# A change to a kernel

A Trainium2 kernel in raw Bass. Each change is traced through the code before it is run; then its result is given, and at the end why.

## The inputs

From the reference program:

~~~python
kernel_name = 'mk_hybrid_d1_jaxref_r8_09f96b'
~~~

The reference program's inputs, by name, type and shape:

~~~text
L0_attn_a_x: float32 [4, 256, 256]
L0_attn_a_w_dq: float32 [192, 256]
L0_attn_a_w_uq: float32 [256, 192]
L0_attn_a_w_dkv: float32 [64, 256]
L0_attn_a_w_uk: float32 [256, 64]
L0_attn_a_w_uv: float32 [256, 64]
L0_attn_a_w_qr: float32 [1024, 192]
L0_attn_a_w_kr: float32 [1024, 256]
L0_attn_a_w_out: float32 [256, 256]
L0_attn_b_Wq: float32 [256, 256]
L0_attn_b_Wk: float32 [256, 64]
L0_attn_b_Wv: float32 [256, 64]
L0_attn_b_Wo: float32 [256, 256]
L0_ffn_router_w: float32 [8, 256]
L0_ffn_Wg: float32 [8, 688, 256]
L0_ffn_Wu: float32 [8, 688, 256]
L0_ffn_Wd: float32 [8, 256, 688]
~~~

## The kernel

This version passes the check below. Parts that the changes do not touch are left out, as marked.

~~~python
import math
from contextlib import ExitStack
import numpy as np
import concourse.bass as bass
from concourse import mybir
F32 = mybir.dt.float32
BF16 = mybir.dt.bfloat16
U16 = mybir.dt.uint16
I32 = mybir.dt.int32
U32 = mybir.dt.uint32
ALU = mybir.AluOpType
ACT = mybir.ActivationFunctionType
AX = mybir.AxisListType.X
P = 128
B, S, D = 4, 256, 256
T = B * S
NT = T // P
KD = D // P
EPS = 1e-5
HA, HDA, RD, CQ, CKV = 16, 16, 64, 192, 64
# ... lines 21 to 24 left out
CQH = CQ // 2
RA = 96
PARTS = 3
# ... lines 28 to 30 left out
E, I, TOPK = 8, 688, 2
IH = I // 2
GU = 2 * I
CH = [115, 115, 115, 115, 114, 114]
CO = [0, 115, 230, 345, 460, 574]
ROUTED = T * TOPK
SLOTS_T = (ROUTED - E) // P + E
SLOTS = SLOTS_T * P
def shape_constants():
    def bf16(x):
        return (np.ascontiguousarray(x, dtype=np.float32).view(np.uint32) >> 16).astype(np.uint16)
# ... lines 42 to 52 left out
    masks = np.stack([np.concatenate([none, diag], 1), np.concatenate([diag.T, none], 1)], 1)
    sel = np.arange(PARTS * 32)[:, None] % 32 == np.arange(32)[None, :]
    tri = q[:, None] < q[None, :]
    e = np.arange(E, dtype=np.float32)
    small = np.concatenate([
        e,
        np.repeat(e[:, None], E, 1).T.reshape(-1) * P,
        (e[None, :] < e[:, None]).astype(np.float32).reshape(-1),
        np.arange(24, dtype=np.float32),
    ]).astype(np.float32)
# ... lines 63 to 69 stand in the diff
        def sb(name, shape, dt):
            return ctx.enter_context(nc.sbuf_tensor(name, shape, dt))
        def sem(name):
            return ctx.enter_context(nc.semaphore(name))
        wgu = sb("wgu", [P, E * KD * GU], F32)
        R1 = sb("R1", [P, E * 6 * D], F32)
        R2 = sb("R2", [P, 6144], F32)
        xres = sb("xres", [P, NT, D], F32)
        XN = sb("XN", [P, NT * D], F32)
        xnT = sb("xnT", [P, KD, T], F32)
# ... lines 80 to 85 left out
        ident = sb("ident_sb", [P, P], F32)
# ... lines 87 to 89 left out
        xn = XN[:, :].rearrange("p (t d) -> p t d", t=NT)
# ... lines 91 to 121 left out
        nmax = XN[:, 1536:1600].rearrange("p (q h) -> p q h", q=2)
        nrem = XN[:, 1600:1664].rearrange("p (q h) -> p q h", q=2)
        rec = XN[:, 1664:1672].rearrange("p (q j) -> p q j", q=2)
        nparts = XN[:, 1672:1768].bitcast(BF16).rearrange("p (q n h) -> p q n h", q=2, n=PARTS)
# ... lines 126 to 128 left out
        bst = stat[:, 0:NT * 6].rearrange("p (t n) -> p t n", t=NT)
        mv = stat[:, 48:48 + NT * 2].rearrange("p (t n) -> p t n", t=NT)
        var = stat[:, 64:72]
        std = stat[:, 72:80]
        rstd = stat[:, 80:88]
        slot = stat[:, 88:104].bitcast(I32)
        w01 = sb("w01", [P, 2, NT], F32)
# ... lines 136 to 141 left out
        yo = R2[:, o:o + 512].rearrange("p (n d) -> p n d", n=2); o += 512
        rw = R2[:, o:o + KD * E].rearrange("p (k e) -> p k e", k=KD); o += KD * E
# ... lines 144 to 151 left out
        ntl = R2[:, o:o + E]; o += E
        base = R2[:, o:o + E]; o += E
        posb = R2[:, o:o + 64].rearrange("p (t e) -> p t e", t=NT); o += 64
        slf = R2[:, o:o + 16]; o += 16
        ecm = R2[0:1, o:o + 24 * 7].rearrange("p (i e) -> p i e", e=7); o += 168
        eidf = R2[0:1, o:o + 24]; o += 24
        eid = R2[0:1, o:o + 24].bitcast(I32); o += 24
        dlt = R2[:, o:o + NT]; o += NT
        ex1 = R2[:, o:o + NT]; o += NT
        den = R2[:, o:o + NT]; o += NT
# ... lines 162 to 167 stand in the diff
        qsb = [st[0:RBZ, 0:HB * S // 2].bitcast(BF16).rearrange("p (h s) -> p h s", h=HB) for st in heads_b]
        ksb = [st[0:RBZ, HB * S // 2:].bitcast(BF16).rearrange("p (h s) -> p h s", h=KVB) for st in heads_b]
        vall = R2[:, 5120:5120 + NT * 64].rearrange("p (t n) -> p t n", t=NT)
        rtb = PTR[:, 0:2048].rearrange("p (m c a s) -> p m c a s", m=2, c=2, a=2)
        rsb = PTR[:, 2048:3072].rearrange("p (m a s) -> p m a s", m=2, a=2)
        rem = XN[:, 0:512].rearrange("p (a s) -> p a s", a=2)
        qparts = XN[:, 512:2048].bitcast(BF16).rearrange("p (m n a s) -> p m n a s", m=2, n=PARTS, a=2)
# ... lines 175 to 250 stand in the diff
            return (GB, (lambda h: qsb[b % 2][:, h, :]), (lambda h: ksb[b % 2][:, h // 4, :]), (lambda h: h // 4), HDB,
                    SCALE_B, wob)
# ... lines 253 to 255 left out
        def banks(l, g, shifted):
            first = 3 * (g % 2) if l == 0 else 0 if shifted else 3
            return BK[first:first + 3]
        def scores_tensor(l, b, g):
            s = AT[l]
            G, q, k, v, hd, scale, wo = heads(l, b)
            bank = banks(l, g, False)
            if g == 0 and l == 0:
                if b == 0:
                    nc.tensor.wait_ge(PA["evac_v"], 2 * len(BY_V))
                    nc.tensor.wait_ge(PA["evac_s"], 2 * len(BY_S))
                nc.tensor.wait_ge(PA["placed_k"], b * PLACED_K + PLACED_K)
                nc.tensor.wait_ge(s["placed"], b * PLACED_A + PLACED_A)
            if g == 0 and l == 2:
                if b == 0:
                    nc.tensor.wait_ge(PB["vall"], 1)
                    nc.tensor.wait_ge(PB["prod"], B + 1)
                nc.tensor.wait_ge(s["placed"], b * PLACED_B + PLACED_B)
            if g == G // 2 and l == 2:
                nc.tensor.wait_ge(PB["placed_2"], b * PLACED_B + PLACED_B)
            def free(i):
                if l == 2:
                    later(nc.tensor, s["maxima"], max(3 * (b * G + g - 1) + i + 1, 0))
                    if i == 2 and g == 0:
                        later(nc.tensor, s["max_e"], b)
                elif i == 0 and g >= 2:
                    nc.tensor.wait_ge(s["maxima"], b * 3 * G + 3 * (g - 1))
# ... lines 283 to 303 left out
            nc.tensor.wait_ge(s["lo"], b + 1)
# ... lines 305 to 315 left out
                nc.tensor.wait_ge(s["max_e"], b + 1)
            def free(i):
                if l == 2:
                    later(nc.tensor, s["exps"], max(3 * (b * G + g - 1) + i + 1, 0))
                elif i == 0 and g < 2:
                    nc.tensor.wait_ge(s["maxima"], (b + 1) * 3 * G)
                elif i == 0:
                    nc.tensor.wait_ge(s["exps"], b * 3 * G + 3 * (g - 1))
# ... lines 324 to 350 left out
            nc.tensor.wait_ge(s["exps"], b * 3 * G + 3 * (g + 1))
            later(nc.tensor, s["pv_e"], b * G + g)
            if g == (2 if l else 0):
                later(nc.tensor, s["added"], b)
            if g == 0 and l == 0:
                nc.tensor.wait_ge(PA["evac_s"], (b + 1) * len(BY_S))
            elif g == 0:
                nc.tensor.wait_ge(s["values"], b + 1)
# ... lines 359 to 370 left out
            nc.tensor.wait_ge(s["pv_e"], b * G + g + 1)
# ... lines 372 to 377 left out
        def all_t_tensor(l, b):
            s = AT[l]
            G = heads(l)[0]
            nc.tensor.wait_ge(s["divided"], b * G + G)
            for kk in range(KD):
                for t in range(2):
                    last = nc.tensor.transpose(BK[7][:, (2 * kk + t) * P:(2 * kk + t + 1) * P],
                                               otok[:, t, kk * P:(kk + 1) * P], ident[:, :])
            last.then_inc(s["all_t"], 1)
        def project_tensor(l, b):
            s = AT[l]
            G, wo = heads(l)[0], heads(l)[6]
            nc.tensor.wait_ge(s["all_e"], b + 1)
            if l == 2 and b < B - 1:
                nc.tensor.wait_ge(s["pv_e"], (b + 1) * G + 2)
            for t in range(2):
                for kk in range(KD):
                    last = nc.tensor.matmul(BK[6][:, t * D:(t + 1) * D], oT[:, kk, t * P:(t + 1) * P], wo[:, kk, :],
                                            start=kk == 0, stop=kk == KD - 1)
            last.then_inc(s["projected"], 1)
        def add_vector(l, b):
# ... lines 399 to 401 left out
            nc.vector.tensor_tensor(xb, xb, BK[6][:, :].rearrange("p (q d) -> p q d", q=2), ALU.add).then_inc(s["added"], 1)
        def maxima_vector(l, b, g):
            s = AT[l]
            G = heads(l)[0]
            bank = banks(l, g, False)
            nc.vector.wait_ge(s["scores"], b * 3 * G + 3 * g + 1)
            nc.vector.tensor_reduce(nmax[:, 0, 4 * g:4 * g + 4], bank[0][:, :].rearrange("p (n s) -> p n s", n=4),
                                    AX, ALU.max, negate=True).then_inc(s["maxima"], 1)
            for i in range(2):
                nc.vector.wait_ge(s["scores"], b * 3 * G + 3 * g + 2 + i)
                nc.vector.tensor_reduce(nmax[:, 1, 4 * g + 2 * i:4 * g + 2 * i + 2],
                                        bank[1 + i][:, :].rearrange("p (n s) -> p n s", n=2),
                                        AX, ALU.max, negate=True).then_inc(s["maxima"], 1)
        def parts_vector(l, b):
            s = AT[l]
            G = heads(l)[0]
# ... lines 418 to 429 stand in the diff
            n = b * heads(l)[0] + g
            nc.vector.wait_ge(s["pv"], n + 1)
            later(nc.vector, s["out_t"], max(n - 1, 0))
            nc.vector.tensor_copy(oun[:, g % 2, :], BK[6][:, 0:S]).then_inc(s["pv_e"], 1)
        def divide_vector(l, b, g):
            s = AT[l]
# ... lines 436 to 443 stand in the diff
                                    tt[:, :, :, 0:hd], rec[:, :, :, None].broadcast_to([P, 2, 4, hd]),
                                    ALU.mult).then_inc(s["divided"], 1)
        def max_scalar(l, b):
            s = AT[l]
            nc.scalar.wait_ge(s["max_t"], b + 1)
            nc.scalar.activation(nTs[b % 2][:, :], BK[5 if l else 7][0:PARTS * 32, :].bitcast(BF16)[:, 0:S],
                                 ACT.Copy).then_inc(s["max_e"], 1)
        def exps_scalar(l, b, g):
            s = AT[l]
            G, scale = heads(l)[0], heads(l)[5]
            n = b * G + g
            for i in range(3):
                nc.scalar.wait_ge(s["shifted"], 3 * n + i + 1)
                if i == 0:
                    later(nc.scalar, s["pv"], max(n - 1, 0))
                nc.scalar.activation(PT[:, g % 2, i, :], banks(l, g, True)[i][:, :], ACT.Exp, scale=scale).then_inc(s["exps"], 1)
        def out_scalar(l, b):
            s = AT[l]
            nc.scalar.wait_ge(s["all_t"], b + 1)
            nc.scalar.activation(oT[:, :, :], BK[7][:, :].rearrange("p (k s) -> p k s", k=KD), ACT.Copy).then_inc(s["all_e"], 1)
        def attend_a_tensor(b):
            max_tensor(0, b)
            nc.tensor.wait_ge(AT[0]["max_e"], b + 1)
            if 0 < b < B - 1:
                nc.tensor.wait_ge(PA["evac_v"], (b + 2) * len(BY_V))
                nc.tensor.wait_ge(PA["evac_s"], (b + 2) * len(BY_S))
# ... lines 470 to 521 left out
        def attend_b_vector():
# ... lines 523 to 525 left out
            for n in range(RUN + 3):
                b, g = n // GB, n % GB
                ahead = scores_in(n)
# ... lines 529 to 558 left out
        def wait_item(eng, b, i):
            if i in BY_V:
                eng.wait_ge(PA["evac_v"], b * len(BY_V) + BY_V.index(i) + 1)
# ... lines 562 to 567 stand in the diff
                if i >= 6:
                    wait_item(nc.tensor, b, i - 6)
                elif b == 1:
                    wait_item(nc.tensor, 0, i + 6 if i else 12)
                elif b > 1 and i == 0:
                    nc.tensor.wait_ge(AT[0]["maxima"], b * 3 * GA)
                if i == 0:
                    ops = [(bk[0:CQH, m * S:(m + 1) * S], wdq[:, kk, m * CQH:(m + 1) * CQH], xb[kk], kk)
                           for m in range(2) for kk in range(KD)]
                elif i == 1:
                    ops = [(bk[0:CKV, 0:S], wdkv[:, kk, :], xb[kk], kk) for kk in range(KD)]
                elif i < 6:
                    ops = [(bk[:, a * S:(a + 1) * S], wkr[:, kk, ((i - 2) * 2 + a) * P:((i - 2) * 2 + a + 1) * P], xb[kk], kk)
                           for a in range(2) for kk in range(KD)]
                elif i == 6:
                    ops = [(bk[:, m * S:(m + 1) * S], wuq[:, kk, m * P:(m + 1) * P], cqT[:, kk, :], kk)
                           for m in range(2) for kk in range(2)]
                elif i == 7:
                    wait_item(nc.tensor, b, 1)
                    ops = [(bk[:, m * S:(m + 1) * S], wuk[:, m * P:(m + 1) * P], ckvT[:, :], None) for m in range(2)]
                elif i == 8:
                    ops = [(bk[:, m * D:(m + 1) * D], ckvT[:, m * P:(m + 1) * P], wuv[:, :], None) for m in range(2)]
                else:
                    ops = [(bk[:, a * S:(a + 1) * S], wqr[:, kk, ((i - 9) * 2 + a) * P:((i - 9) * 2 + a + 1) * P], cqT[:, kk, :], kk)
                           for a in range(2) for kk in range(2)]
                for dst, w, r, kk in ops:
                    last = nc.tensor.matmul(dst, w, r, start=kk in (0, None), stop=kk in (1, None))
# ... lines 595 to 600 left out
                    nc.vector.tensor_copy(ckvT[:, :], bk[0:CKV, 0:S]).then_inc(PA["evac_v"], 1)
# ... lines 602 to 634 left out
                nc.gpsimd.tensor_tensor(dst[:, 1, :], t[:, 0, 1, :], t[:, 1, 0, :], ALU.add).then_inc(PA["summed"], 1)
# ... lines 636 to 651 left out
        def project_b_tensor():
            s = PB
            for i in range(B + 1):
                bk = BK[i % 2]
                if i >= 2:
                    nc.tensor.wait_ge(s["prod"], i - 1)
                for a in range(2):
                    if i >= 1:
                        for kk in range(KD):
                            last = nc.tensor.matmul(bk[:, a * S:(a + 1) * S], wqb[:, kk, a * P:(a + 1) * P],
                                                    xnT[:, kk, (i - 1) * S:i * S], start=kk == 0, stop=kk == KD - 1)
                    else:
                        for b in range(B):
                            for kk in range(KD):
                                last = nc.tensor.matmul(bk[32 * b:32 * b + 32, a * S:(a + 1) * S],
# ... lines 667 to 669 left out
                last.then_inc(s["item"], 1)
            for t in range(NT):
                for kk in range(KD):
                    last = nc.tensor.matmul(BK[2][:, t * 64:(t + 1) * 64], xnT[:, kk, t * P:(t + 1) * P],
                                            wkvb[:, kk, 64:128], start=kk == 0, stop=kk == KD - 1)
            last.then_inc(s["item"], 1)
        def project_b_vector():
            s = PB
            def split(i):
                hi, mid, lo = (qparts[:, i % 2, n, :, :] for n in range(PARTS))
                rs = rsb[:, i % 2, :, :]
                nc.vector.wait_ge(s["summed"], i + 1)
                if i == 2:
# ... lines 683 to 694 stand in the diff
                table = rope if i >= 1 else ropek
                nc.vector.wait_ge(s["item"], i + 1)
                if i >= 2:
                    nc.vector.wait_ge(s["summed"], i - 1)
                nc.vector.tensor_tensor(rtb[:, i % 2, 0, :, :], bk, table[:, 0, None, :].broadcast_to([P, 2, S]), ALU.mult)
                nc.vector.tensor_tensor(rtb[:, i % 2, 1, :, :], bk, table[:, 1, None, :].broadcast_to([P, 2, S]),
                                        ALU.mult).then_inc(s["prod"], 1)
# ... lines 702 to 704 left out
            nc.vector.wait_ge(s["stored0"], 16 * 2)
            nc.vector.wait_ge(s["stored1"], 16 * 2)
        def project_b_gpsimd():
            s = PB
            for i in range(B + 1):
                m = i % 2
                nc.gpsimd.wait_ge(s["prod"], i + 1)
                if i >= 2:
                    nc.gpsimd.wait_ge(s["lo"], i - 1)
                nc.gpsimd.tensor_tensor(rsb[:, m, 0, :], rtb[:, m, 0, 0, :], rtb[:, m, 1, 1, :], ALU.subtract)
                nc.gpsimd.tensor_tensor(rsb[:, m, 1, :], rtb[:, m, 0, 1, :], rtb[:, m, 1, 0, :], ALU.add).then_inc(s["summed"], 1)
            nc.gpsimd.wait_ge(s["summed"], B + 1)
            nc.gpsimd.memset(heads_b[1][64:RBZ, :], 0.0).then_inc(s["zeroed"], 1)
# ... lines 718 to 727 left out
        def store_b_scalar():
            for i in range(B + 1):
                nc.scalar.wait_ge(PB["lo"], i + 1)
                for b in range(B) if i == 0 else [i - 1]:
                    if i == 0:
                        dst, src, stored = k_d[b], qparts[32 * b:32 * b + 32, 0, :, :, :], PB["stored_k"]
                    else:
                        dst, src, stored = q_d[b], qparts[:, i % 2, :, :, :], PB[f"stored{i % 2}"]
                    nc.scalar.dma_start(dst.rearrange("(m i) h s -> (i h) m s", i=HDB // 2),
                                        src.rearrange("p n a s -> p (n a) s")).then_inc(stored, 16)
        def place_b_sync(b):
# ... lines 739 to 746 left out
            for half in range(2):
                if b >= 2:
                    nc.sync.wait_ge(AT[2]["shifted"], (b - 2) * 3 * GB + (half + 1) * 3 * GB // 2)
# ... lines 750 to 757 left out
        def route_tensor(l):
            s = FF[l]
            for t in range(NT):
                for kk in range(KD):
                    last = nc.tensor.matmul(BK[7][:, t * E:(t + 1) * E], xnT[:, kk, t * P:(t + 1) * P], rw[:, kk, :],
                                            start=kk == 0, stop=kk == KD - 1)
            last.then_inc(s["logits"], 1)
            nc.tensor.wait_ge(s["count"], 1)
            for t in range(NT + 1):
                for u in range(t + 1) if t < NT else range(NT):
                    if t < NT:
                        lhsT = tri if u == t else onesb
                        stop = u == t
                    else:
                        lhsT, stop = onesb, u == NT - 1
# ... lines 773 to 788 stand in the diff
            v.tensor_tensor(dlt, mx[:, :, 1], mx[:, :, 0], ALU.subtract).then_inc(s["dlt"], 1)
            link(*[v.max_index(mi[:, t, :], mx[:, t, :], lg[:, t, :]) for t in range(NT)])
            link(v.tensor_copy(idf, mi[:, :, 0:2].rearrange("p t k -> p k t")))
            link(*[v.tensor_tensor(oh[:, k, :, :], small[:, None, 0:E].broadcast_to([P, NT, E]),
                                   idf[:, k, :, None].broadcast_to([P, NT, E]), ALU.is_equal) for k in range(TOPK)])
            v.tensor_tensor(cnt.rearrange("p (t e) -> p t e", t=NT), oh[:, 0, :, :], oh[:, 1, :, :], ALU.add).then_inc(s["count"], 1)
            v.wait_ge(s["exp1"], 1)
            link(v.tensor_scalar_add(den, ex1, 1.0))
            link(v.reciprocal(w01[:, 0, :], den))
            link(v.tensor_tensor(w01[:, 1, :], ex1, w01[:, 0, :], ALU.mult))
            v.wait_ge(s["rank1"], 1)
# ... lines 800 to 810 left out
            v.tensor_copy(slot, slf).then_inc(s["slot"], 1)
            link(v.tensor_tensor(ecm, small[0:1, 136:160, None].broadcast_to([1, 24, 7]),
                                 base[0:1, None, 1:E].broadcast_to([1, 24, 7]), ALU.is_ge))
            link(v.tensor_reduce(eidf, ecm, AX, ALU.add))
            v.tensor_copy(eid, eidf).then_inc(s["eid"], 1)
        def route_scalar(l):
            s = FF[l]
            nc.scalar.wait_ge(s["dlt"], 1)
            nc.scalar.activation(ex1, dlt, ACT.Exp).then_inc(s["exp1"], 1)
# ... lines 820 to 825 stand in the diff
            for t in range(NT):
                for k in range(TOPK):
# ... lines 828 to 845 stand in the diff
            later(nc.tensor, s["x_e"], i)
            for kk in range(KD):
                last = nc.tensor.transpose(BK[6][:, kk * P:(kk + 1) * P], xs[:, p, kk * P:(kk + 1) * P], ident[:, :])
            last.then_inc(s["x_t"], 1)
        def expert_of(i):
            return nc.tensor.value_load(eid[0:1, bass.ds(i, 1)], min_val=0, max_val=E - 1)
        def tile_up(l, i, n, p, e):
            s = FF[l]
            nc.tensor.wait_ge(s["x_e"], i + 1)
            for half in range(2):
                later(nc.tensor, s["hid"], 2 * i)
                for gu in range(2):
                    for kk in range(KD):
                        last = nc.tensor.matmul(BK[2 * half + gu][:, 0:IH], xsT[:, p, kk, :],
                                                wgu[:, bass.ds(e * (KD * GU) + (kk * GU + gu * I + half * IH), IH)],
                                                start=kk == 0, stop=kk == KD - 1)
                    last.then_inc(s["gu"], 1)
        def tile_hidden(l, i, n, p):
# ... lines 864 to 867 left out
            for c in range(6):
                last = nc.tensor.transpose(BK[4 + c // 4][0:CH[c], (c % 4) * P:(c % 4 + 1) * P],
# ... lines 870 to 872 left out
        def tile_down(l, i, n, p, e):
# ... lines 874 to 876 left out
            later(nc.tensor, s["y_e"], i)
            for c in range(6):
                last = nc.tensor.matmul(BK[7][:, 0:D], hT[0:CH[c], p, c, :],
# ... lines 880 to 940 left out
        def experts_scalar(l):
# ... lines 942 to 957 left out
            tile_scalar_2(l, SLOTS_T - 1, (SLOTS_T - 1) // 2, 0)
            tile_scalar_y(l, SLOTS_T - 1, (SLOTS_T - 1) // 2, 0)
        def experts_vector(l):
            tile_vector(l, 0, 0, 0)
            with nc.vector.Fori(0, (SLOTS_T - 1) // 2) as r:
                tile_vector(l, 2 * r + 1, r, 1)
                tile_vector(l, 2 * r + 2, r + 1, 0)
        def experts_sync(l):
            s = FF[l]
# ... lines 967 to 1010 stand in the diff
        @block.sync
# ... lines 1012 to 1018 stand in the diff
            for dst, src in ((wdq, "wdq"), (wdkv, "wdkv"), (wkr, "wkr"), (wuq, "wuq"), (wuk, "wuk"), (wuv, "wuv"),
                             (wqr, "wqr"), (woa, "woa")):
                sp.dma_start(dst, dr[src]).then_inc(s_wa, 16)
            sp.wait_ge(s_wa, 16 * 8)
            for e in range(3):
                load_gate_up(e)
            for dst, src in ((wqb[:, :, :], "wqb"), (wkvb[:, :, :], "wkvb"), (wob[:, :, :], "wob")):
                sp.dma_start(dst, dr[src].rearrange("(k p) n -> p k n", p=P)).then_inc(s_wb, 16)
            sp.wait_ge(s_init, INIT)
            for b in range(B):
                place_a_sync(b)
            sp.wait_ge(AT[0]["shifted"], (B - 1) * 3 * GA)
            sp.wait_ge(PA["placed_k"], B * PLACED_K)
            sp.wait_ge(AT[0]["placed"], B * PLACED_A)
            wdv = R1[:, :].rearrange("p (e m) -> p e m", e=E)
            for e in range(E):
                sp.dma_start(wdv[0:CH[0], e, 0:4 * D], dr["wd4"][e]).then_inc(s_wd, 16)
                sp.dma_start(wdv[0:CH[5], e, 4 * D:6 * D], dr["wd2"][e]).then_inc(s_wd, 16)
            sp.wait_ge(AT[0]["pv"], (B - 1) * GA)
            for e in range(3, E):
                if e == 5:
                    sp.wait_ge(AT[0]["shifted"], B * 3 * GA)
# ... lines 1041 to 1046 stand in the diff
            sp.dma_start(ropek, dr["rope_k"]).then_inc(s_const, 16)
            place_b_sync(0)
            for b in range(1, B):
                place_b_sync(b)
            sp.wait_ge(AT[2]["shifted"], (B - 1) * 3 * GB)
            for e in range(6, E):
# ... lines 1053 to 1062 stand in the diff
            pool.memset(PTR[:, :], 0.0).then_inc(s_init, 1)
            pool.memset(vaug[:, :], 1.0).then_inc(s_init, 1)
            pool.memset(vaug2, 1.0).then_inc(s_init, 1)
            pool.memset(R1[0:32, 0:2 * HA * S], 0.0).then_inc(s_init, 1)
            pool.memset(room(ODD, 2 * HA * S)[0:32, :], 0.0).then_inc(s_init, 1)
            pool.wait_ge(s_init, INIT)
# ... lines 1069 to 1086 stand in the diff
            project_a_vector(1)
            for b in range(B):
                maxima_a_vector(b)
                if 0 < b < B - 1:
# ... lines 1091 to 1110 stand in the diff
            act.wait_ge(s_init, INIT)
            project_a_scalar(0)
            project_a_scalar(1)
# ... lines 1114 to 1128 left out
            norm_scalar(3)
            route_scalar(3)
            experts_scalar(3)
# ... lines 1132 to 1139 stand in the diff
            for b in range(B):
                for g in range(GA):
# ... lines 1142 to 1145 left out
                if 0 < b < B - 1:
                    project_a_tensor(b + 1)
# ... lines 1148 to 1166 stand in the diff
    import concourse.bacc as bacc
    from concourse.bass_utils import run_bass_kernel_spmd
    a = {n: np.asarray(v) for n, v in inputs.items()}
# ... lines 1170 to 1173 left out
    def chunked(w, k):
        return w.T.reshape(k, -1, w.shape[0]).transpose(1, 0, 2)
    def even_odd(w, h):
        return w.reshape(D, h, HDB // 2, 2).transpose(0, 3, 2, 1).reshape(D, -1)
    down = a["L0_ffn_Wd"].transpose(0, 2, 1)
# ... lines 1179 to 1194 left out
    dr = {n: nc.dram_tensor(f"in_{n}", v.shape, mybir.dt.from_np(v.dtype), kind="ExternalInput").ap()
# ... lines 1196 to 1200 left out
~~~

## The check

Each version is built for the chip and then run in the instruction-level simulator with its race detector on. The run must end, and the outputs must be finite and agree with the reference within bounds. A version can fail by a data race, a semaphore race, a deadlock, NaN or inf, wrong values, a read of memory that it has not written, or a refusal by the build. The simulator fills memory that was never written with NaN and refuses most reads of bytes that still belong to an earlier tile. The race detector takes semaphore waits and drains, with what follows from them, as order. Queue order serves between TensorE's matmuls and transposes, except in the row-tile case below; on another engine it does not order a compute instruction's write after an earlier compute instruction's read, whatever the distance. It also counts as data races, when nothing orders them, two engines on one PSUM bank and 32-partition quadrant, reads included; two matmuls from different row tiles of one tiling mode into one bank and quadrant; and two Pool instructions in which different Q7 cores both read or both write the same 16 partitions, the cores being counted from each operand's start partition. A wait on an engine's compute instruction covers its earlier compute instructions. Most reads of SBUF or PSUM bytes last written under another tensor's name are refused, padding included.

## Change 1, to the kernel above

~~~diff
--- before.py
+++ after.py
@@ -63,7 +63,9 @@
     small = np.broadcast_to(small, (P, small.size)).copy()
     return {"rope_a": rope_a, "rope_b": rope_b, "rope_k": rope_k, "masks": bf16(masks), "sel": bf16(sel), "tri": bf16(tri),
             "ident": np.eye(P, dtype=np.float32), "identb": bf16(np.eye(P)),
-            "onesb": bf16(np.ones((P, P))), "small": small}
+            "onesb": bf16(np.ones((P, P))), "small": small,
+            "ids": (np.arange(TOPK * NT)[None, :] * P + q[:, None]).astype(np.int32),
+            "unused": (TOPK * T + np.arange(SLOTS)[:, None]).astype(np.int32)}
 def build_hybrid(nc, dr, out):
     ctx = ExitStack()
     with ctx:
@@ -162,6 +164,8 @@
         tri = R2[:, o:o + 64].bitcast(BF16); o += 64
         onesb = R2[:, o:o + 64].bitcast(BF16); o += 64
         small = R2[:, o:o + 160]; o += 160
+        ids = R2[:, o:o + 16].bitcast(I32); o += 16
+        rows = R2[:, o:o + 2].bitcast(I32); o += 2
         assert o <= 6144, o
         yg = PTR[:, 0:2048].rearrange("p (n k d) -> p n k d", n=4, k=2)
         heads_b = [room(6 * KD * GU, (HB + KVB) * S // 2), R2[:, 0:(HB + KVB) * S // 2]]
@@ -175,76 +179,89 @@
         ropek = R2[:, 5632:6144].rearrange("p (c s) -> p c s", c=2)
         BK = [ctx.enter_context(nc.psum_tensor(f"bank{i}", [P, 512], F32)) for i in range(8)]
         xs_d = nc.dram_tensor("slots_in", [SLOTS, D], F32, kind="Internal").ap()
-        ys_d = nc.dram_tensor("slots_out", [SLOTS, D], F32, kind="Internal").ap()
+        y_d = nc.dram_tensor("rows_out", [TOPK * T + SLOTS, D], F32, kind="Internal").ap()
+        rows_d = {l: nc.dram_tensor(f"row_of_slot{l}", [SLOTS, 1], I32, kind="Internal").ap() for l in (1, 3)}
         q_d = nc.dram_tensor("q_parts", [B, PARTS * HDB, HB, S], BF16, kind="Internal").ap()
         k_d = nc.dram_tensor("k_parts", [B, PARTS * HDB, KVB, S], BF16, kind="Internal").ap()
         s_const = sem("s_const")
-        s_x = sem("s_x")
+        s_x = [sem(f"s_x{b}") for b in range(B)]
         s_wa = sem("s_wa")
         s_wb = sem("s_wb")
         s_wgu = sem("s_wgu")
         s_wd = sem("s_wd")
+        s_rows = sem("s_rows")
         s_zero = sem("s_zero")
         s_init = sem("s_init")
         s_out = sem("s_out")
+        s_own = sem("s_own")
         def named(prefix, names):
             return {n: sem(f"{prefix}_{n}") for n in names.split()}
-        LN = [named(f"ln{l}", "own vareps root normed transposed evac_s evac_v") for l in range(4)]
-        AN = ("placed values scores maxima hi rest mid lo max_t max_e shifted exps pv pv_e out_t recips "
+        LN = [named(f"ln{l}", "vareps root normed transposed evac") for l in range(4)]
+        AN = ("placed values scores maxima lo max_t max_e shifted exps pv pv_e out_t "
               "divided all_t all_e projected added")
         AT = {0: named("at0", AN), 2: named("at2", AN)}
         PA = named("pa", "item evac_s evac_v summed placed_k")
-        PB = named("pb", "placed_2 item prod summed hi rest mid lo stored_k stored0 stored1 zeroed vall")
-        FN = ("own consts logits count rank1 "
+        PB = named("pb", "placed_2 item prod summed lo stored_k stored0 stored1 zeroed vall")
+        FN = ("consts logits count rank1 "
               "slot eid dlt exp1 scatter xs0 xs1 x_t x_e gu silu hid hid_t hte_v hte_s "
-              "down y_e ys0 ys1 g0 g1 g2 g3 added")
+              "down y_e row0 row1 rows ys0 ys1 g0 g1 g2 g3 added")
         FF = {1: named("ff1", FN), 3: named("ff3", FN)}
         def later(eng, sem, count):
             if not (isinstance(count, int) and count == 0):
                 eng.wait_ge(sem, count)
-        def norm_vector(l, x_ready):
+        own = [0]
+        def link(*ops):
+            for op in ops:
+                op.then_inc(s_own, 1)
+            own[0] += len(ops)
+            nc.vector.wait_ge(s_own, own[0])
+        def stats_vector(l, b, x_ready=None):
             s = LN[l]
-            for t in range(NT):
-                if x_ready is not None:
-                    nc.vector.wait_ge(*x_ready(t))
-                nc.vector.bn_stats(bst[:, t, :], xres[:, t, :]).then_inc(s["own"], 1)
-            for t in range(NT):
-                nc.vector.wait_ge(s["own"], t + 1)
-                nc.vector.bn_aggr(mv[:, t, :], bst[:, t, :]).then_inc(s["own"], 1)
-            nc.vector.wait_ge(s["own"], 2 * NT)
-            nc.vector.tensor_scalar_add(var, mv[:, :, 1], EPS).then_inc(s["vareps"], 1)
-            nc.vector.wait_ge(s["root"], 1)
-            nc.vector.reciprocal(rstd, std).then_inc(s["own"], 1)
-            nc.vector.wait_ge(s["own"], 2 * NT + 1)
-            for t in range(NT):
-                nc.vector.tensor_scalar(xn[:, t, :], xres[:, t, :], mv[:, t, 0:1], rstd[:, t:t + 1],
-                                        ALU.subtract, ALU.mult).then_inc(s["normed"], 1)
-            for t in range(1, NT, 2):
-                nc.vector.wait_ge(s["transposed"], t + 1)
-                nc.vector.tensor_copy(xnT[:, :, t * P:(t + 1) * P],
-                                      BK[t % 4][:, 0:KD * P].rearrange("p (k s) -> p k s", k=KD)
-                                      ).then_inc(s["evac_v"], 1)
+            v = nc.vector
+            tiles = range(2 * b, 2 * b + 2)
+            if x_ready is not None:
+                v.wait_ge(*x_ready)
+            link(*[v.bn_stats(bst[:, t, :], xres[:, t, :]) for t in tiles])
+            link(*[v.bn_aggr(mv[:, t, :], bst[:, t, :]) for t in tiles])
+            v.tensor_scalar_add(var[:, 2 * b:2 * b + 2], mv[:, 2 * b:2 * b + 2, 1], EPS).then_inc(s["vareps"], 1)
+        def normed_vector(l, b):
+            s = LN[l]
+            v = nc.vector
+            v.wait_ge(s["root"], b + 1)
+            link(v.reciprocal(rstd[:, 2 * b:2 * b + 2], std[:, 2 * b:2 * b + 2]))
+            for t in range(2 * b, 2 * b + 2):
+                last = v.tensor_scalar(xn[:, t, :], xres[:, t, :], mv[:, t, 0:1], rstd[:, t:t + 1],
+                                       ALU.subtract, ALU.mult)
+                last.then_inc(s["normed"], 1)
+        def root_scalar(l, b):
+            s = LN[l]
+            nc.scalar.wait_ge(s["vareps"], b + 1)
+            nc.scalar.activation(std[:, 2 * b:2 * b + 2], var[:, 2 * b:2 * b + 2], ACT.Sqrt).then_inc(s["root"], 1)
+        def evac_scalar(l, b):
+            s = LN[l]
+            nc.scalar.wait_ge(s["transposed"], b + 1)
+            nc.scalar.activation(xnT[:, :, b * S:(b + 1) * S], BK[b][:, :].rearrange("p (k s) -> p k s", k=KD),
+                                 ACT.Copy).then_inc(s["evac"], 1)
+        def norm_tensor(l, b):
+            s = LN[l]
+            nc.tensor.wait_ge(s["normed"], 2 * b + 2)
+            for k in range(KD):
+                for t in range(2):
+                    last = nc.tensor.transpose(BK[b][:, k * S + t * P:k * S + (t + 1) * P],
+                                               xn[:, 2 * b + t, k * P:(k + 1) * P], ident[:, :])
+            last.then_inc(s["transposed"], 1)
+        def norm_vector(l, ahead):
+            for b in range(B + 1):
+                if b < B:
+                    stats_vector(l, b, ahead(b))
+                if b >= 1:
+                    normed_vector(l, b - 1)
         def norm_scalar(l):
-            s = LN[l]
-            nc.scalar.wait_ge(s["vareps"], 1)
-            nc.scalar.activation(std, var, ACT.Sqrt).then_inc(s["root"], 1)
-            for t in range(0, NT, 2):
-                nc.scalar.wait_ge(s["transposed"], t + 1)
-                nc.scalar.activation(xnT[:, :, t * P:(t + 1) * P],
-                                     BK[t % 4][:, 0:KD * P].rearrange("p (k s) -> p k s", k=KD),
-                                     ACT.Copy).then_inc(s["evac_s"], 1)
-        def norm_tensor(l):
-            s = LN[l]
-            for t in range(NT):
-                nc.tensor.wait_ge(s["normed"], t + 1)
-                if t >= 4:
-                    nc.tensor.wait_ge(s["evac_v" if t % 2 else "evac_s"], (t - 4) // 2 + 1)
-                for k in range(KD):
-                    last = nc.tensor.transpose(BK[t % 4][:, k * P:(k + 1) * P], xn[:, t, k * P:(k + 1) * P], ident[:, :])
-                last.then_inc(s["transposed"], 1)
-        def wait_normed(eng, l):
-            eng.wait_ge(LN[l]["evac_s"], NT // 2)
-            eng.wait_ge(LN[l]["evac_v"], NT // 2)
+            for b in range(B + 1):
+                if b < B:
+                    root_scalar(l, b)
+                if b >= 1:
+                    evac_scalar(l, b - 1)
         def heads(l, b=0):
             if l == 0:
                 return GA, (lambda h: qst[b % 2][:, h, :]), (lambda h: kst[b % 2][:, h, :]), (lambda h: h), HDA, SCALE_A, woa
@@ -418,12 +435,9 @@
             nh = 4 * G
             nc.vector.wait_ge(s["maxima"], (b + 1) * 3 * G)
             later(nc.vector, s["max_t"], b)
-            nc.vector.tensor_copy(nparts[:, :, 0, 0:nh], nmax[:, :, 0:nh]).then_inc(s["hi"], 1)
-            nc.vector.wait_ge(s["hi"], b + 1)
-            nc.vector.tensor_tensor(nrem[:, :, 0:nh], nmax[:, :, 0:nh], nparts[:, :, 0, 0:nh], ALU.subtract).then_inc(s["rest"], 1)
-            nc.vector.wait_ge(s["rest"], b + 1)
-            nc.vector.tensor_copy(nparts[:, :, 1, 0:nh], nrem[:, :, 0:nh]).then_inc(s["mid"], 1)
-            nc.vector.wait_ge(s["mid"], b + 1)
+            link(nc.vector.tensor_copy(nparts[:, :, 0, 0:nh], nmax[:, :, 0:nh]))
+            link(nc.vector.tensor_tensor(nrem[:, :, 0:nh], nmax[:, :, 0:nh], nparts[:, :, 0, 0:nh], ALU.subtract))
+            link(nc.vector.tensor_copy(nparts[:, :, 1, 0:nh], nrem[:, :, 0:nh]))
             nc.vector.tensor_tensor(nparts[:, :, 2, 0:nh], nrem[:, :, 0:nh], nparts[:, :, 1, 0:nh], ALU.subtract).then_inc(s["lo"], 1)
         def pv_vector(l, b, g):
             s = AT[l]
@@ -436,8 +450,7 @@
             G, hd = heads(l)[0], heads(l)[4]
             tt = BK[7][:, 0:S].rearrange("p (q j c) -> p q j c", q=2, c=32)
             nc.vector.wait_ge(s["out_t"], b * G + g + 1)
-            nc.vector.reciprocal(rec[:, :, :], tt[:, :, :, hd]).then_inc(s["recips"], 1)
-            nc.vector.wait_ge(s["recips"], b * G + g + 1)
+            link(nc.vector.reciprocal(rec[:, :, :], tt[:, :, :, hd]))
             if g == 0:
                 later(nc.vector, s["all_t"], b)
             nc.vector.tensor_tensor(otok[:, :, 4 * g * hd:4 * (g + 1) * hd].rearrange("p q (j c) -> p q j c", j=4),
@@ -562,6 +575,8 @@
             else:
                 eng.wait_ge(PA["evac_s"], b * len(BY_S) + BY_S.index(i) + 1)
         def project_a_tensor(b):
+            if b < 2:
+                nc.tensor.wait_ge(LN[0]["evac"], B)
             xb = [xnT[:, kk, bass.ds(b * S, S)] for kk in range(KD)]
             for i in range(ITEMS):
                 bk = BK[i % 6]
@@ -683,12 +698,9 @@
                     nc.vector.wait_ge(s["stored_k"], 16 * B)
                 elif i > 2:
                     nc.vector.wait_ge(s[f"stored{i % 2}"], 16)
-                nc.vector.tensor_copy(hi, rs).then_inc(s["hi"], 1)
-                nc.vector.wait_ge(s["hi"], i + 1)
-                nc.vector.tensor_tensor(rem[:, :, :], rs, hi, ALU.subtract).then_inc(s["rest"], 1)
-                nc.vector.wait_ge(s["rest"], i + 1)
-                nc.vector.tensor_copy(mid, rem[:, :, :]).then_inc(s["mid"], 1)
-                nc.vector.wait_ge(s["mid"], i + 1)
+                link(nc.vector.tensor_copy(hi, rs))
+                link(nc.vector.tensor_tensor(rem[:, :, :], rs, hi, ALU.subtract))
+                link(nc.vector.tensor_copy(mid, rem[:, :, :]))
                 nc.vector.tensor_tensor(lo, rem[:, :, :], mid, ALU.subtract).then_inc(s["lo"], 1)
             for i in range(B + 1):
                 bk = BK[i % 2][:, :].rearrange("p (a s) -> p a s", a=2)
@@ -773,16 +785,10 @@
                     last = nc.tensor.matmul(BK[6][:, t * E:(t + 1) * E], lhsT[:, :], cnt[:, u * E:(u + 1) * E],
                                             start=u == 0, stop=stop)
             last.then_inc(s["rank1"], 1)
-        owned = {1: 0, 3: 0}
         def route_vector(l):
             s = FF[l]
             v = nc.vector
-            def link(*ops):
-                for op in ops:
-                    op.then_inc(s["own"], 1)
-                owned[l] += len(ops)
-                v.wait_ge(s["own"], owned[l])
-            v.wait_ge(s["consts"], 16 * 4)
+            v.wait_ge(s["consts"], 16 * 5)
             v.wait_ge(s["logits"], 1)
             link(v.tensor_copy(lg, BK[7][:, 0:NT * E].rearrange("p (t e) -> p t e", t=NT)))
             link(*[v.max(mx[:, t, :], lg[:, t, :]) for t in range(NT)])
@@ -820,6 +826,7 @@
         def scatter_gpsimd(l):
             s = FF[l]
             nc.gpsimd.wait_ge(s["slot"], 1)
+            nc.gpsimd.wait_ge(s["consts"], 16 * 5)
             nc.gpsimd.wait_ge(LN[l]["normed"], NT)
             if l == 1:
                 nc.gpsimd.wait_ge(s_zero, 16)
@@ -828,18 +835,30 @@
                     nc.gpsimd.indirect_dma_start(
                         xs_d[:, :], bass.IndirectOffsetOnAxis(ap=slot[:, k * NT + t:k * NT + t + 1], axis=0),
                         xn[:, t, :], None).then_inc(s["scatter"], 16)
+            nc.gpsimd.wait_ge(s_rows, 16 * 2)
+            for t in range(NT):
+                for k in range(TOPK):
+                    nc.gpsimd.indirect_dma_start(
+                        rows_d[l][:, :], bass.IndirectOffsetOnAxis(ap=slot[:, k * NT + t:k * NT + t + 1], axis=0),
+                        ids[:, k * NT + t:k * NT + t + 1], None).then_inc(s["rows"], 16)
         def load_tile(l, i, n, p):
             s = FF[l]
             nc.sync.dma_start(xs[:, p, :], xs_d[bass.ds(i * P, P), :]).then_inc(s[f"xs{p}"], 16)
-        def store_tile(l, i, n, p):
-            s = FF[l]
-            nc.sync.wait_ge(s["y_e"], i + 1)
-            nc.sync.dma_start(ys_d[bass.ds(i * P, P), :], yo[:, p, :]).then_inc(s[f"ys{p}"], 16)
-        def tile_sync(l, i, n, p, load=True):
-            if load:
-                nc.sync.wait_ge(FF[l]["x_t"], i + 1)
-                load_tile(l, i + 2, n + 1, p)
-            store_tile(l, i - 2, n - 1, p)
+        def tile_sync(l, i, n, p):
+            nc.sync.wait_ge(FF[l]["x_t"], i + 1)
+            load_tile(l, i + 2, n + 1, p)
+        def load_rows(l, i, p):
+            nc.gpsimd.dma_start(rows[:, p:p + 1], rows_d[l][bass.ds(i * P, P), :]).then_inc(FF[l][f"row{p}"], 16)
+        def tile_gpsimd(l, i, n, p, nxt=True):
+            s = FF[l]
+            g = nc.gpsimd
+            g.wait_ge(s[f"row{p}"], 16 * (n + 1))
+            g.wait_ge(s["y_e"], i + 1)
+            g.indirect_dma_start(y_d[:, :], bass.IndirectOffsetOnAxis(ap=rows[:, p:p + 1], axis=0),
+                                 yo[:, p, :], None).then_inc(s[f"ys{p}"], 16)
+            if nxt:
+                g.wait_ge(s[f"ys{p}"], 16 * (n + 1))
+                load_rows(l, i + 2, p)
         def tile_transpose(l, i, n, p):
             s = FF[l]
             nc.tensor.wait_ge(s[f"xs{p}"], 16 * (n + 1))
@@ -967,44 +986,49 @@
             nc.sync.wait_ge(s["scatter"], 16 * TOPK * NT)
             load_tile(l, 0, 0, 0)
             load_tile(l, 1, 0, 1)
-            for i in range(2):
-                nc.sync.wait_ge(s["x_t"], i + 1)
-                load_tile(l, i + 2, 1, i)
-            with nc.sync.Fori(1, (SLOTS_T - 3) // 2) as r:
+            with nc.sync.Fori(0, (SLOTS_T - 3) // 2) as r:
                 tile_sync(l, 2 * r, r, 0)
                 tile_sync(l, 2 * r + 1, r, 1)
             tile_sync(l, SLOTS_T - 3, (SLOTS_T - 3) // 2, 0)
-            for i in range(SLOTS_T - 2, SLOTS_T + 2):
-                store_tile(l, i - 2, i // 2 - 1, i % 2)
-        def gather_gpsimd(l):
-            s = FF[l]
-            nc.gpsimd.wait_ge(s["ys0"], 16 * ((SLOTS_T + 1) // 2))
-            nc.gpsimd.wait_ge(s["ys1"], 16 * (SLOTS_T // 2))
+        def experts_gpsimd(l):
+            s = FF[l]
+            nc.gpsimd.wait_ge(s["rows"], 16 * TOPK * NT)
+            load_rows(l, 0, 0)
+            load_rows(l, 1, 1)
+            for i in range(SLOTS_T):
+                tile_gpsimd(l, i, i // 2, i % 2, nxt=i + 2 < SLOTS_T)
+        def fetch_sync(l):
+            s = FF[l]
+            nc.sync.wait_ge(s["ys0"], 16 * ((SLOTS_T + 1) // 2))
+            nc.sync.wait_ge(s["ys1"], 16 * (SLOTS_T // 2))
+            rows = y_d[0:TOPK * T, :].rearrange("(k t p) d -> t p k d", k=TOPK, p=P)
             for t in range(NT):
                 if t >= 4:
-                    nc.gpsimd.wait_ge(s["added"], t - 3)
-                for k in range(TOPK):
-                    nc.gpsimd.indirect_dma_start(
-                        yg[:, t % 4, k, :], None, ys_d[:, :],
-                        bass.IndirectOffsetOnAxis(ap=slot[:, k * NT + t:k * NT + t + 1], axis=0)
-                    ).then_inc(s[f"g{t % 4}"], 16)
-        def combine_vector(l):
-            s = FF[l]
-            for t in range(NT):
-                nc.vector.wait_ge(s[f"g{t % 4}"], 32 * (t // 4 + 1))
-                nc.vector.scalar_tensor_tensor(out=xres[:, t, :], in0=yg[:, t % 4, 0, :], scalar=w01[:, 0, t:t + 1],
-                                               in1=xres[:, t, :], op0=ALU.mult, op1=ALU.add).then_inc(s["own"], 1)
-                owned[l] += 1
-                nc.vector.wait_ge(s["own"], owned[l])
-                nc.vector.scalar_tensor_tensor(out=xres[:, t, :], in0=yg[:, t % 4, 1, :], scalar=w01[:, 1, t:t + 1],
-                                               in1=xres[:, t, :], op0=ALU.mult, op1=ALU.add).then_inc(s["added"], 1)
+                    nc.sync.wait_ge(s["added"], t - 3)
+                nc.sync.dma_start(yg[:, t % 4, :, :], rows[t]).then_inc(s[f"g{t % 4}"], 16)
+                if l == 3 and t >= 4:
+                    output_sync(t - 4)
+        def output_sync(t):
+            nc.sync.wait_ge(FF[3]["added"], t + 1)
+            nc.sync.dma_start(out[t * P:(t + 1) * P, :], xres[:, t, :]).then_inc(s_out, 16)
+        def combine_vector(l, b):
+            s = FF[l]
+            v = nc.vector
+            for t in range(2 * b, 2 * b + 2):
+                v.wait_ge(s[f"g{t % 4}"], 16 * (t // 4 + 1))
+                link(v.scalar_tensor_tensor(out=xres[:, t, :], in0=yg[:, t % 4, 0, :], scalar=w01[:, 0, t:t + 1],
+                                                      in1=xres[:, t, :], op0=ALU.mult, op1=ALU.add))
+                v.scalar_tensor_tensor(out=xres[:, t, :], in0=yg[:, t % 4, 1, :], scalar=w01[:, 1, t:t + 1],
+                                       in1=xres[:, t, :], op0=ALU.mult, op1=ALU.add).then_inc(s["added"], 1)
+            return s["added"], 2 * b + 2
         def load_gate_up(e):
             nc.sync.dma_start(wgu[:, e * KD * GU:(e + 1) * KD * GU].rearrange("p (k n) -> p k n", k=KD),
                               dr["wgu"][e].rearrange("(k p) n -> p k n", p=P)).then_inc(s_wgu, 16)
         def route_consts_sync(l):
             s = FF[l]
             nc.sync.wait_ge(AT[l - 1]["projected"], B)
-            for dst, src in ((tri.bitcast(U16), "tri"), (onesb.bitcast(U16), "onesb"), (small, "small"), (rw, "rw")):
+            for dst, src in ((tri.bitcast(U16), "tri"), (onesb.bitcast(U16), "onesb"), (small, "small"), (rw, "rw"),
+                             (ids, "ids")):
                 nc.sync.dma_start(dst, dr[src]).then_inc(s["consts"], 16)
         INIT = 5
         block = ctx.enter_context(nc.Block())
@@ -1012,7 +1036,7 @@
         def _(sp):
             xd = dr["x"].rearrange("(t p) d -> p t d", p=P)
             for t in range(0, NT, 2):
-                sp.dma_start(xres[:, t:t + 2, :], xd[:, t:t + 2, :]).then_inc(s_x, 16)
+                sp.dma_start(xres[:, t:t + 2, :], xd[:, t:t + 2, :]).then_inc(s_x[t // 2], 16)
             for dst, src in ((ident[:, :], "ident"), (identb[:, :].bitcast(U16), "identb"), (masks[:, :, :].bitcast(U16), "masks"),
                              (sel[:, :].bitcast(U16), "sel"), (rope[:, :, :], "rope_a")):
                 sp.dma_start(dst, dr[src]).then_inc(s_const, 16)
@@ -1041,6 +1065,7 @@
                 load_gate_up(e)
             route_consts_sync(1)
             experts_sync(1)
+            fetch_sync(1)
             sp.wait_ge(PA["evac_v"], B * len(BY_V))
             sp.dma_start(rope[:, :, :], dr["rope_b"]).then_inc(s_const, 16)
             sp.wait_ge(FF[1]["eid"], 1)
@@ -1053,10 +1078,9 @@
                 load_gate_up(e)
             route_consts_sync(3)
             experts_sync(3)
-            od = out.rearrange("(t p) d -> p t d", p=P)
-            for t in range(NT):
-                sp.wait_ge(FF[3]["added"], t + 1)
-                sp.dma_start(od[:, t, :], xres[:, t, :]).then_inc(s_out, 16)
+            fetch_sync(3)
+            for t in range(NT - 4, NT):
+                output_sync(t)
             sp.wait_ge(s_out, 16 * NT)
         @block.gpsimd
         def _(pool):
@@ -1069,18 +1093,21 @@
             pool.wait_ge(s_wa, 16 * 8)
             pool.dma_start(xs_d.rearrange("(n p) d -> p n d", p=P),
                            PTR[:, None, 0:D].broadcast_to([P, SLOTS_T, D])).then_inc(s_zero, 16)
+            for l in (1, 3):
+                pool.dma_start(rows_d[l], dr["unused"]).then_inc(s_rows, 16)
             for b in range(B):
                 project_a_gpsimd(b)
             scatter_gpsimd(1)
-            gather_gpsimd(1)
+            experts_gpsimd(1)
             pool.wait_ge(AT[0]["pv"], B * GA)
             pool.memset(vaug[:, :], 1.0).then_inc(s_init, 1)
             project_b_gpsimd()
             scatter_gpsimd(3)
-            gather_gpsimd(3)
+            experts_gpsimd(3)
         @block.vector
         def _(dve):
-            norm_vector(0, lambda t: (s_x, 16 * 4))
+            norm_vector(0, lambda b: (s_x[b], 16))
+            dve.wait_ge(LN[0]["transposed"], B)
             dve.memset(nparts[:, :, :, :], 0.0)
             dve.wait_ge(s_const, 16 * 5)
             project_a_vector(0)
@@ -1091,20 +1118,20 @@
                     project_a_vector(b + 1)
                 attend_a_vector(b)
             add_vector(0, B - 1)
-            norm_vector(1, lambda t: (AT[0]["added"], B))
+            norm_vector(1, lambda b: (AT[0]["added"], B))
             route_vector(1)
             experts_vector(1)
             dve.wait_ge(FF[1]["gu"], 4 * SLOTS_T)
             dve.memset(heads_b[0][64:RBZ, :], 0.0).then_inc(PB["zeroed"], 1)
-            combine_vector(1)
-            norm_vector(2, lambda t: (FF[1]["added"], t + 1))
+            norm_vector(2, lambda b: combine_vector(1, b))
             dve.wait_ge(s_const, 16 * 7)
             project_b_vector()
             attend_b_vector()
-            norm_vector(3, lambda t: (AT[2]["added"], B))
+            norm_vector(3, lambda b: (AT[2]["added"], B))
             route_vector(3)
             experts_vector(3)
-            combine_vector(3)
+            for b in range(B):
+                combine_vector(3, b)
         @block.scalar
         def _(act):
             norm_scalar(0)
@@ -1132,8 +1159,8 @@
         @block.tensor
         def _(pe):
             pe.wait_ge(s_const, 16 * 5)
-            norm_tensor(0)
-            wait_normed(pe, 0)
+            for b in range(B):
+                norm_tensor(0, b)
             pe.wait_ge(s_wa, 16 * 8)
             project_a_tensor(0)
             project_a_tensor(1)
@@ -1148,19 +1175,22 @@
                 attend_a_tensor(b)
             all_t_tensor(0, B - 1)
             project_tensor(0, B - 1)
-            norm_tensor(1)
-            wait_normed(pe, 1)
-            pe.wait_ge(FF[1]["consts"], 16 * 4)
+            for b in range(B):
+                norm_tensor(1, b)
+            pe.wait_ge(LN[1]["evac"], B)
+            pe.wait_ge(FF[1]["consts"], 16 * 5)
             route_tensor(1)
             experts_tensor(1)
-            norm_tensor(2)
-            wait_normed(pe, 2)
+            for b in range(B):
+                norm_tensor(2, b)
+            pe.wait_ge(LN[2]["evac"], B)
             pe.wait_ge(s_wb, 16 * 3)
             project_b_tensor()
             attend_b_tensor()
-            norm_tensor(3)
-            wait_normed(pe, 3)
-            pe.wait_ge(FF[3]["consts"], 16 * 4)
+            for b in range(B):
+                norm_tensor(3, b)
+            pe.wait_ge(LN[3]["evac"], B)
+            pe.wait_ge(FF[3]["consts"], 16 * 5)
             route_tensor(3)
             experts_tensor(3)
 def kernel(**inputs):
~~~

### Trace

1. The hunks, in order.
 - Constants: `ids` [128,16] int32 and `unused` [2944,1] int32.
 - R2: `ids` (16 words) and `rows` (2 words) appended.
 - DRAM: `ys_d` becomes `y_d` [4992,256]; `rows_d` is added for l = 1 and 3.
 - Semaphores: `s_x` becomes a list of four; `s_rows`, `s_own`, `row0`, `row1` and `rows` are new; LN now has five names, with `evac` in place of `evac_s` and `evac_v`; `hi rest mid recips own` go.
 - LayerNorm: done per pair of tiles, bank `BK[b]`, all evacuations on ScalarE.
 - parts, divide and split: waits now go through `link`.
 - `project_a_tensor`: waits for `LN[0]["evac"]`.
 - Routing: `consts` 64 becomes 80; a second scatter writes `rows_d`.
 - Experts: outputs are scattered by Pool and fetched by SP; `combine_vector` feeds norm 2; outputs are interleaved with the fetch.
 - Block bodies: calls adjusted.

2. Sizes. SLOTS_T = (2048-8)//128 + 8 = 23 and SLOTS = 2944. The largest `unused` value is 2048+2943 = 4991, below the 4992 rows of `y_d`. `ids` holds (k*8+t)*128+q, which equals k*1024+t*128+q. The fetch view `"(k t p) d -> t p k d"` reads that same row. R2 growth is 18 words, guarded by `assert o <= 6144`; part of the sum is in omitted lines. The printed semaphore lists give 14 + 20 + 34 + 5 + 10 + 62 = 145, below the 256 on the core, of which some are reserved.

3. Can `link` be met by the wrong increments? It increments `s_own` once per op and waits for the running total. All printed callers are on VectorE and unrolled in Python: norm, parts, divide, split, route and combine. The total at each wait needs every linked op so far. `experts_vector` has a `Fori`, but no printed `link` is inside it. Every wait is for the exact full count.

4. Norm on VectorE. For b=0: two `bn_stats`, wait 2, two `bn_aggr`, wait 4, then `var[:,0:2]`, vareps=1. For b=1: vareps=2, then `normed_vector(0)` waits root>=1. ScalarE runs root 0, root 1, evac 0, root 2, evac 1, root 3, evac 2, evac 3. Evac 0 needs transposed>=1, hence normed>=2, which follows stats 1 and needs only root>=1. No cycle at b=0. At b=4 VectorE only norms pair 3, after root=4, and ScalarE evacuates pair 3. The same-engine chain stats to aggr to `var` to root to `rstd` to `tensor_scalar` has a wait at each link.

5. PSUM in the norm. Bank b receives columns k*256+t*128, up to 512 fp32, exactly one bank. The evacuation view `"p (k s) -> p k s"` has s=256 and matches `xnT[:, :, b*S:(b+1)*S]`. TensorE writes bank b+1 while ScalarE reads b, so there is no shared bank. Four banks for four pairs need no reuse wait. Is the next user of the banks ordered? `project_a_tensor` waits evac>=4 when b<2; the other layers have `pe.wait_ge(LN[l]["evac"], B)`.

6. The removed VectorE evacuations carried waits on `transposed`. For layer 0, the following write to `nparts` lies in XN, read by the transposes. The added `dve.wait_ge(LN[0]["transposed"], B)` replaces them. For layer 1, the next VectorE work waits `logits`, after evac 4. For layer 2, `rem` and `qparts` overwrite XN, but `s["item"]` comes from TensorE after its transposes. Layer 3 again goes through `logits`.

7. Layer 0 input. `s_x[b]` receives one DMA and 16 increments, and the wait is for 16, the full count. The earlier single semaphore needed 64; the split one stays exact.

8. Expert loads on SP. `Fori(0, 10)` covers i=0..19, loading tiles 2..21 with `x_t>=i+1`; the closing call i=20 loads 22. Tiles 0 and 1 are preloaded. The transpose that frees `xs[p]` is the wait's producer.

9. `rows_d`. Both are filled from `unused`; Pool waits `s_rows>=32`, all of two DMAs, before any scatter of `ids`. `ids` needs consts>=80, and five DMAs each add 16. Sixteen scatters add 256 and `experts_gpsimd` waits for 256 before reading. Several indirect scatters are in flight on one DRAM tensor with distinct rows, since slots are distinct. Does the race detector treat an indirect write as covering the whole tensor? The unchanged `xs_d` scatter issues sixteen likewise with no waits between and passes, and the destinations here are equally disjoint.

10. `tile_gpsimd` by hand. i=0: waits row0>=16 and y_e>=1, scatters `yo[:,0]`, waits ys0>=16, then loads rows for tile 2. i=1 does the same with row1 and ys1. i=2: row0>=32, y_e>=3, ys0 reaches 32. i=20: n=10, ys0>=176, loads tile 22. i=21 and 22 do not reload. Final ys0 = 192 and ys1 = 176; `fetch_sync` waits 16*12 and 16*11. Overwriting `rows[:,p]` is closed by the ys wait, because the offsets are consumed by then. ScalarE's guard on rewriting `yo` is in omitted lines; the ys increments keep their names and counts.

11. Does every fetched row exist? The 2048 assignments have distinct slots, so each row 0..2047 of `y_d` is written once per layer. Padding slots write rows 2048+slot, which no one reads. Their `xs_d` data was zeroed or is a finite earlier value.

12. Fetch and combine. t=0..3 fill the four `yg` slots, each adding 16 to g; t=4 waits added>=1. `combine_vector` waits 16*(t//4+1): 16, then 32. In norm 2, combine b=0 and 1 give added=4, which lets SP issue t=7. Combine b=2 runs before `normed_vector(1)` and needs only g0, g1. Norm 2 needs nothing from SP after these fetches. The returned pair (added, 2b+2) orders `bn_stats` after the second accumulation into `xres`. The first accumulation is linked.

13. Moved queue work. Rope and `ropek` loads now follow `fetch_sync(1)` on SP. `ropek` writes R2 from 5632; ys waits cover all users of `rows` and, through Pool, of `ids`. `vall` at 5120:5632 may overlap them, but ScalarE writes it only after TensorE's `item`, which follows VectorE's `prod` and so g, which follows ys. Pool does not itself wait for its last two scatters before its memset in R2; `prod` comes from VectorE after the g waits, which orders them.

14. Reuse of `y_d` by layer 3: the layer 1 fetches are all waited for by VectorE through g, and layer 3's `y_e` descends from that. `slot` and `rows` are rewritten along the same chain.

15. Output. For l=3, t>=4 stores tile t-4 after added>=t-3; the last four come from `range(NT-4, NT)`. Eight stores, final wait 128, no later write to `xres`. In this layer no norm follows, so the ignored return value is harmless.

16. Legality. Indirect DMAs are on Pool, plain fetches on SP, and no operand is in PSUM for either. The new DMAs keep dtype equal. The [2944,1] copy is contiguous on both sides, far from any limit the skill gives.

17. Weighing. No printed line gives a fault. The riskiest new access is the scatter through `rows[:, p:p+1]` with its reload, closed by `g.wait_ge(s[f"ys{p}"], 16 * (n + 1))`. The remaining risk is omitted lines that use a dropped name or an old count. The forecast is that this version will pass.

Verdict before the run: it passes the check (chance of passing: 85 in 100).

### Result

The version passed the check.

## Why change 1 passed

A near version failed with a data race:

~~~text
RaceCondition: Single-core race (core 0)
WRITE(XN) without proper synchronization with prior op WRITE(XN) which is DVE instruction #31, but this WRITE is only synchronized with DVE instructions through #30.
[cut]
~~~

From that version to this one:

~~~diff
--- before.py
+++ after.py
@@ -996,10 +996,6 @@
             load_rows(l, 0, 0)
             load_rows(l, 1, 1)
-            with nc.gpsimd.Fori(0, (SLOTS_T - 3) // 2) as r:
-                tile_gpsimd(l, 2 * r, r, 0)
-                tile_gpsimd(l, 2 * r + 1, r, 1)
-            tile_gpsimd(l, SLOTS_T - 3, (SLOTS_T - 3) // 2, 0)
-            tile_gpsimd(l, SLOTS_T - 2, (SLOTS_T - 3) // 2, 1, nxt=False)
-            tile_gpsimd(l, SLOTS_T - 1, (SLOTS_T - 1) // 2, 0, nxt=False)
+            for i in range(SLOTS_T):
+                tile_gpsimd(l, i, i // 2, i % 2, nxt=i + 2 < SLOTS_T)
         def fetch_sync(l):
             s = FF[l]
@@ -1112,4 +1108,5 @@
         def _(dve):
             norm_vector(0, lambda b: (s_x[b], 16))
+            dve.wait_ge(LN[0]["transposed"], B)
             dve.memset(nparts[:, :, :, :], 0.0)
             dve.wait_ge(s_const, 16 * 5)
~~~

`nparts` is `XN[:, 1672:1768]`, inside `xn` tile 6, which spans 1536 to 1792. The change deletes VectorE's own evacuations of the LayerNorm transposes, and with them the waits on `s["transposed"]` that protected `dve.memset(nparts[:, :, :, :], 0.0)` in the earlier kernel. The new `normed_vector` ends on two `tensor_scalar` writes that increment only `normed`; VectorE does not wait for that. The line that restores order is `dve.wait_ge(LN[0]["transposed"], B)`. TensorE reaches the fourth increment only after `nc.tensor.wait_ge(s["normed"], 2 * b + 2)` with b=3, so both last writes and all transposes come before the memset.

The near version lacks this line. Its message reports a WRITE(XN) unordered with DVE instruction #31 and synchronized only through #30. Counting VectorE compute operations from 1, eight per pair, #30 is the last `reciprocal`, covered by `link`, and #31 is the write of `xn[:, 6, :]`. The second write is likely the memset. The rule, given by the stated check and this message, is that issue order on VectorE does not order the two writes. The missing wait also leaves the transposes' reads of tile 6 open to the memset. On a chip that could put zeros into `xnT` (not run).

The trace in hindsight. The forecast was right. Step 6 decided it: it listed the waits removed with the evacuations, placed `nparts` in XN and quoted the replacing wait. It gave only the transposes' reads as the reason; the near version's message names the write after write, which the same wait closes through `normed`. Step 17 put the greatest risk in the Pool scatter, while the tested weak place was step 6's. Recounted: 145 named semaphores, 4992 rows, ys totals 192 and 176, eight output stores giving 128. The pass settles step 9's question about unordered indirect writes for the checker. The guard on `yo` in step 10 and part of the R2 sum in step 2 rested on left-out lines; the pass settles the sum, which `assert o <= 6144` guards, and the guard on `yo` for the simulator only.

To carry over. When a change moves PSUM evacuations off an engine, list the waits that leave with them, and check that engine's next write into an aliased buffer against both its own last writes there and the other engines' reads.
